# A change to a kernel

A Trainium2 kernel in raw Bass. Each change is traced through the code before it is run; then its result is given, and at the end why.

## The inputs

From the reference program:

~~~python
kernel_name = 'mk_cond_resid_d4_seqx_r2_0e01d8'
~~~

The reference program's inputs, by name, type and shape:

~~~text
x: float32 [128, 128, 512]
itok_B_0_7: int32 [128]
condB_deltat: float32 [128]
itok_B_0_63: int32 [128]
itok_B_0_8: int32 [128]
L0_cond_weight: float32 [8, 512, 512]
L0_cond_bias: float32 [8, 512]
L1_cond_amplitudes: float32 [64]
L1_cond_frequencies: float32 [64]
L2_cond_W: float32 [64, 512, 512]
L2_cond_b: float32 [64, 512]
L3_cond_W1: float32 [10, 512, 128]
L3_cond_b1: float32 [10, 128]
L3_cond_W2: float32 [10, 128, 512]
L3_cond_b2: float32 [10, 512]
L3_cond_gamma: float32 [10, 512]
L3_cond_beta: float32 [10, 512]
~~~

## The kernel

This version passes the check below.

~~~python
import concourse.bass as bass
from concourse import mybir
from contextlib import ExitStack
fp32 = mybir.dt.float32
fp32r = mybir.dt.float32r
i32 = mybir.dt.int32
ALU = mybir.AluOpType
ACT = mybir.ActivationFunctionType
LN_EPS = 1e-5
PI = 3.14159265358979
PI_BELOW = 3.1415925
TWO_PI = (6.28125, 1.9350051879882812e-3, 3.0199159819388e-7)
ROUND = 12582912.0
def conditioned_residual_stack(
    nc: bass.Bass,
    xT: bass.AP,
    subject: bass.AP,
    category: bass.AP,
    language: bass.AP,
    delta_t: bass.AP,
    W0T: bass.AP,
    b0: bass.AP,
    amp_tok: bass.AP,
    freq_tok: bass.AP,
    W2: bass.AP,
    b2: bass.AP,
    W1: bass.AP,
    b1T: bass.AP,
    Wup: bass.AP,
    bup: bass.AP,
    gamma: bass.AP,
    beta: bass.AP,
    out: bass.AP,
):
    B, P, C, N = xT.shape
    S, D = b0.shape
    K = b2.shape[0]
    L, A = b1T.shape[1], b1T.shape[0]
    U = 4
    SOON, LATER = 2 * U, B // 4
    YB = 4
    XB = 4
    LAST = B - 1
    WD = C * D
    ctx = ExitStack()
    with ctx:
        def sb(name, shape, dt=fp32):
            return ctx.enter_context(nc.sbuf_tensor(name, shape, dt))
        def pb(name, shape):
            return ctx.enter_context(nc.psum_tensor(name, shape, fp32))
        def sem(name):
            return ctx.enter_context(nc.semaphore(name))
        w1_sb = sb("w1_sb", [P, L * C * A])
        wup_sb = sb("wup_sb", [A, L * D])
        bup_sb = sb("bup_sb", [P, L * D])
        gamma_sb = sb("gamma_sb", [P, L * D])
        beta_sb = sb("beta_sb", [P, L * D])
        b1_sb = sb("b1_sb", [A, L])
        ident = sb("ident", [P, P])
        signed_swap = sb("signed_swap", [N, N])
        ids = sb("ids", [1, 5 * B], i32)
        cos1 = sb("cos1", [N, B])
        sin1 = sb("sin1", [N, B])
        eps = sb("eps", [N, 1])
        minus_half = sb("minus_half", [N, 1])
        w0_in = sb("w0_in", [P, WD])
        b0_in = sb("b0_in", [P, D])
        w0_hi = sb("w0_hi", [P, WD], fp32r)
        w0_lo = sb("w0_lo", [P, WD], fp32r)
        b0_sb = sb("b0_sb", [P, D])
        x_in = [sb(f"x_in{i}", [P, C * N]) for i in range(XB)]
        x_hi = sb("x_hi", [P, C * N], fp32r)
        x_lo = sb("x_lo", [P, C * N], fp32r)
        w2_in = [sb(f"w2_in{i}", [P, WD]) for i in range(2)]
        w2_hi = sb("w2_hi", [P, WD], fp32r)
        w2_lo = sb("w2_lo", [P, WD], fp32r)
        b2_in = [sb(f"b2_in{i}", [P, D]) for i in range(2)]
        x1 = sb("x1", [N, D])
        diag = sb("diag", [N, N])
        mix = sb("mix", [N, N])
        x2T_hi = sb("x2T_hi", [P, C * N], fp32r)
        x2T_lo = sb("x2T_lo", [P, C * N], fp32r)
        x3 = [sb(f"x3_{i}", [N, D]) for i in range(YB)]
        x3T = sb("x3T", [P, C * N])
        h = sb("h", [N, A])
        hT = sb("hT", [A, N])
        yb = [sb(f"yb{i}", [N, D]) for i in range(YB)]
        stats = sb("stats", [N, 6])
        mean_var = sb("mean_var", [N, 2])
        var_eps = sb("var_eps", [N, 1])
        rstd = sb("rstd", [N, 1])
        ps_l0 = pb("ps_l0", [N, D])
        ps_mix = pb("ps_mix", [P, C * N])
        ps_l2 = pb("ps_l2", [N, D])
        ps_x3T = pb("ps_x3T", [P, C * N])
        ps_h = pb("ps_h", [N, A])
        ps_hT = pb("ps_hT", [A, N])
        ps_up = pb("ps_up", [N, D])
        def column(n):
            return stats_cols[:, n:n + 1]
        stats_cols = sb("stats_cols", [P, 16])
        icols = stats_cols[:, 8:12].bitcast(i32)
        cols = stats_cols[:, 0:5]
        dt_col, amp_col, freq_col = (stats_cols[:, n:n + 1] for n in (5, 6, 7))
        key_col, rank = (stats_cols[:, n:n + 1] for n in (12, 13))
        irows = x3[0][:, 0:2 * B].bitcast(i32)
        place_row = x3[0][:, 2 * B:3 * B]
        subject_row = x3[0][:, 3 * B:4 * B]
        key_row = x3T[:, 0:B]
        compared = x3T[:, B:2 * B]
        same = x3T[:, 2 * B:3 * B]
        dt_wide = x3T[:, 3 * B:4 * B]
        onehot = h[:, :]
        ang, turns, angle_sin, angle_cos = (x1[:, n * B:(n + 1) * B] for n in range(4))
        dt_sb, power, sine, cosine = (x3[YB - 1][:, n * B:(n + 1) * B] for n in range(4))
        small_loaded = sem("small_loaded")
        w1_loaded = sem("w1_loaded")
        bup_loaded = sem("bup_loaded")
        wup_loaded = sem("wup_loaded")
        beta_loaded = sem("beta_loaded")
        gamma_loaded = sem("gamma_loaded")
        w0_loaded = sem("w0_loaded")
        x_loaded = [sem(f"x_loaded{i}") for i in range(XB)]
        w2_loaded = [sem(f"w2_loaded{i}") for i in range(2)]
        b2_loaded = [sem(f"b2_loaded{i}") for i in range(2)]
        out_stored = [sem(f"out_stored{i}") for i in range(YB)]
        zeroed = sem("zeroed")
        consts_made = sem("consts_made")
        places_made = sem("places_made")
        onehot_made = sem("onehot_made")
        sorted_done = sem("sorted_done")
        ids_made = sem("ids_made")
        dt_made = sem("dt_made")
        power_made = sem("power_made")
        chained = sem("chained")
        angles_reduced = sem("angles_reduced")
        trig_made = sem("trig_made")
        coef_made = sem("coef_made")
        w0_folded = sem("w0_folded")
        w0_hi_made = sem("w0_hi_made")
        w0_lo_made = sem("w0_lo_made")
        b0_made = sem("b0_made")
        x_hi_made = sem("x_hi_made")
        x_lo_made = sem("x_lo_made")
        l0_done = sem("l0_done")
        mix_done = sem("mix_done")
        l2_done = sem("l2_done")
        x3T_done = sem("x3T_done")
        h_done = sem("h_done")
        hT_done = sem("hT_done")
        up_done = sem("up_done")
        x1_made = sem("x1_made")
        diag_made = sem("diag_made")
        mix_made = sem("mix_made")
        x2T_hi_made = sem("x2T_hi_made")
        x2T_lo_made = sem("x2T_lo_made")
        w2_folded = sem("w2_folded")
        w2_hi_made = sem("w2_hi_made")
        w2_lo_made = sem("w2_lo_made")
        x3_made = sem("x3_made")
        x3T_made = sem("x3T_made")
        h_made = sem("h_made")
        hT_made = sem("hT_made")
        x3bias_made = sem("x3bias_made")
        x3beta_made = sem("x3beta_made")
        y_made = sem("y_made")
        stats_made = sem("stats_made")
        mean_made = sem("mean_made")
        var_eps_made = sem("var_eps_made")
        rstd_made = sem("rstd_made")
        scaled_made = sem("scaled_made")
        out_made = sem("out_made")
        block = ctx.enter_context(nc.Block())
        def sample_of(eng, s):
            return eng.value_load(ids[0:1, bass.ds(s, 1)], min_val=0, max_val=B - 1)
        def subject_of(eng, s):
            return eng.value_load(ids[0:1, bass.ds(B + s, 1)], min_val=0, max_val=S - 1)
        def category_of(eng, s):
            return eng.value_load(ids[0:1, bass.ds(2 * B + s, 1)], min_val=0, max_val=K - 1)
        def language_of(eng, s):
            return eng.value_load(ids[0:1, bass.ds(3 * B + s, 1)], min_val=0, max_val=L - 1)
        def is_first(eng, s):
            return eng.value_load(ids[0:1, bass.ds(4 * B + s, 1)], min_val=0, max_val=1)
        def diagonal_of(tile):
            return bass.AP(tile[:, :].tensor, 0, [[WD, P], [D + P, C], [1, P]])
        def loads_of(j, s, n):
            return (s - j) * (16 // n) + 16 * (j // n) + 16
        halves = (slice(0, WD // 2), slice(WD // 2, WD))
        def over_samples(step):
            def run(eng):
                for s in range(U):
                    step(s, s, s)
                with nc.Fori(U, B - 2 * U + 1, U, engines=[eng.engine]) as i:
                    for j in range(U):
                        step(i + j, U, j)
                for j in range(U):
                    step(B - U + j, B - U + j, j)
            return run
        @block.sync
        def _(sp):
            sp.dma_start(irows[:, B:2 * B], subject.partition_broadcast(P)).then_inc(small_loaded, 16)
            for n, ids_dram in enumerate((subject, category, language)):
                sp.dma_start(icols[:, n + 1:n + 2], ids_dram.rearrange("a b -> b a")).then_inc(small_loaded, 16)
            sp.dma_start(dt_col, delta_t.rearrange("a b -> b a")).then_inc(small_loaded, 16)
            sp.dma_start(amp_col, amp_tok).then_inc(small_loaded, 16)
            sp.dma_start(freq_col, freq_tok).then_inc(small_loaded, 16)
            sp.dma_start(w1_sb[:, :], W1.rearrange("p l c a -> p (l c a)")).then_inc(w1_loaded, 16)
            sp.dma_start(bup_sb[:, :], bup.rearrange("l d -> (l d)").partition_broadcast(P)).then_inc(bup_loaded, 16)
            sp.wait_ge(ids_made, 2)
            def load_w0(s, k):
                if k == 0:
                    sub = subject_of(sp, s)
                    sp.dma_start(w0_in[:, :], W0T[bass.ds(sub, 1)].rearrange("o p c d -> p (o c d)")).then_inc(w0_loaded, 16)
                    sp.dma_start(b0_in[:, :], b0[bass.ds(sub, 1)].rearrange("o d -> (o d)").partition_broadcast(P))\
                        .then_inc(w0_loaded, 16)
                    return
                sp.wait_ge(w0_lo_made, 2 * s)
                sp.wait_ge(b0_made, s)
                first = is_first(sp, s)
                sub = subject_of(sp, s)
                with sp.If(first):
                    sp.dma_start(w0_in[:, :], W0T[bass.ds(sub, 1)].rearrange("o p c d -> p (o c d)")).then_inc(w0_loaded, 16)
                    sp.dma_start(b0_in[:, :], b0[bass.ds(sub, 1)].rearrange("o d -> (o d)").partition_broadcast(P))\
                        .then_inc(w0_loaded, 16)
                with sp.Else():
                    sp.sem_inc(w0_loaded, 32)
            def load_x(s, k, j):
                if k >= XB:
                    sp.wait_ge(x_lo_made, s - XB + 1)
                sp.dma_start(x_in[j % XB][:, :], xT[bass.ds(sample_of(sp, s), 1)].rearrange("o p c n -> p (o c n)"))\
                    .then_inc(x_loaded[j % XB], 16)
            def load_w2(s, k, j):
                cat = category_of(sp, s)
                if k >= 2:
                    sp.wait_ge(w2_lo_made, 2 * s - 2)
                sp.dma_start(w2_in[j % 2][:, :], W2[bass.ds(cat, 1)].rearrange("o p c d -> p (o c d)"))\
                    .then_inc(w2_loaded[j % 2], 16)
            def load_b2(s, k, j):
                cat = category_of(sp, s)
                if k >= 2:
                    sp.wait_ge(x3_made, s - 1)
                sp.dma_start(b2_in[j % 2][:, :], b2[bass.ds(cat, 1)].rearrange("o d -> (o d)").partition_broadcast(P))\
                    .then_inc(b2_loaded[j % 2], 16)
            def store_out(s, j):
                sample = sample_of(sp, s)
                sp.wait_ge(out_made, s + 1)
                sp.dma_start(out[bass.ds(sample, 1)].rearrange("o n d -> n (o d)"), yb[j % YB][:, :])\
                    .then_inc(out_stored[j % YB], 16)
            load_x(0, 0, 0)
            load_w0(0, 0)
            load_w2(0, 0, 0)
            load_b2(0, 0, 0)
            load_x(1, 1, 1)
            load_w2(1, 1, 1)
            load_b2(1, 1, 1)
            load_x(2, 2, 2)
            load_w0(1, 1)
            sp.dma_start(beta_sb[:, :], beta.rearrange("l d -> (l d)").partition_broadcast(P)).then_inc(beta_loaded, 16)
            sp.dma_start(wup_sb[:, :], Wup.rearrange("p l d -> p (l d)")).then_inc(wup_loaded, 16)
            sp.dma_start(b1_sb[:, :], b1T).then_inc(wup_loaded, 16)
            load_x(3, 3, 3)
            load_w0(2, 2)
            sp.dma_start(gamma_sb[:, :], gamma.rearrange("l d -> (l d)").partition_broadcast(P)).then_inc(gamma_loaded, 16)
            def step(s, k, j):
                if k < LAST - 1:
                    load_w2(s + 2, k + 2, j + 2)
                if k >= 2:
                    store_out(s - 2, j - 2)
                if k < LAST - 1:
                    load_b2(s + 2, k + 2, j + 2)
                if k < LAST - 3:
                    load_x(s + 4, k + 4, j + 4)
                if k < LAST - 2:
                    load_w0(s + 3, k + 3)
            over_samples(step)(sp)
            for s in range(B - 2, B):
                store_out(s, s)
            for b in range(YB):
                sp.wait_ge(out_stored[b], 16 * (B // YB))
        @block.gpsimd
        def _(pool):
            pool.iota(icols[:, 0:1], pattern=[[0, 1]], base=0, channel_multiplier=1).then_inc(places_made, 1)
            pool.iota(irows[:, 0:B], pattern=[[1, B]], base=0, channel_multiplier=0).then_inc(places_made, 1)
            pool.memset(ident[:, :], 0.0).then_inc(zeroed, 1)
            pool.memset(signed_swap[:, :], 0.0).then_inc(zeroed, 1)
            pool.memset(minus_half[:, :], -0.5).then_inc(zeroed, 1)
            pool.memset(eps[:, :], LN_EPS).then_inc(zeroed, 1)
            pool.wait_ge(zeroed, 4)
            pool.affine_select(out=ident[:, :], in_=ident[:, :], compare_op=ALU.not_equal, fill=1.0,
                               base=0, pattern=[[-1, P]], channel_multiplier=1).then_inc(consts_made, 1)
            pairs = signed_swap[:, :].rearrange("p (f e) -> p e f", e=2)
            pool.affine_select(out=pairs[:, 1], in_=pairs[:, 1], compare_op=ALU.not_equal, fill=1.0,
                               base=0, pattern=[[-2, N // 2]], channel_multiplier=1).then_inc(consts_made, 1)
            pool.affine_select(out=pairs[:, 0], in_=pairs[:, 0], compare_op=ALU.not_equal, fill=-1.0,
                               base=-1, pattern=[[-2, N // 2]], channel_multiplier=1).then_inc(consts_made, 1)
            pool.wait_ge(dt_made, 1)
            for places in (slice(0, SOON), slice(SOON, LATER)):
                pool.tensor_tensor(power[:, places], amp_col.broadcast_to([N, places.stop - places.start]),
                                   dt_sb[:, places], ALU.pow).then_inc(power_made, 1)
            pool.wait_ge(consts_made, 3)
            def fold_w0(s, k):
                pool.wait_ge(w0_loaded, 32 * s + 32)
                if k == 0:
                    pool.tensor_tensor(diagonal_of(w0_in), diagonal_of(w0_in),
                                       ident[:, :].unsqueeze(1).broadcast_to([P, C, P]), ALU.add).then_inc(w0_folded, 1)
                    return
                first = is_first(pool, s)
                with pool.If(first):
                    pool.tensor_tensor(diagonal_of(w0_in), diagonal_of(w0_in),
                                       ident[:, :].unsqueeze(1).broadcast_to([P, C, P]), ALU.add).then_inc(w0_folded, 1)
                with pool.Else():
                    pool.sem_inc(w0_folded, 1)
            def fold_w2(s, k, j):
                pool.wait_ge(w2_loaded[j % 2], loads_of(j, s, 2))
                pool.tensor_tensor(diagonal_of(w2_in[j % 2]), diagonal_of(w2_in[j % 2]),
                                   ident[:, :].unsqueeze(1).broadcast_to([P, C, P]), ALU.add).then_inc(w2_folded, 1)
            def rest_of_x(s, k, j):
                pool.wait_ge(x_hi_made, s + 1)
                if k >= 1:
                    pool.wait_ge(l0_done, s)
                pool.tensor_tensor(x_lo[:, :], x_in[j % XB][:, :], x_hi[:, :].bitcast(fp32), ALU.subtract).then_inc(x_lo_made, 1)
            def inverse_deviation(s):
                pool.wait_ge(mean_made, s + 1)
                pool.tensor_tensor(var_eps[:, :], mean_var[:, 1:2], eps[:, :], ALU.add).then_inc(var_eps_made, 1)
                pool.wait_ge(var_eps_made, s + 1)
                pool.tensor_tensor(rstd[:, :], var_eps[:, :], minus_half[:, :], ALU.pow).then_inc(rstd_made, 1)
            pool.wait_ge(ids_made, 2)
            rest_of_x(0, 0, 0)
            fold_w0(0, 0)
            fold_w2(0, 0, 0)
            rest_of_x(1, 1, 1)
            fold_w0(1, 1)
            fold_w2(1, 1, 1)
            pool.tensor_tensor(power[:, LATER:], amp_col.broadcast_to([N, B - LATER]), dt_sb[:, LATER:], ALU.pow)\
                .then_inc(power_made, 1)
            pool.wait_ge(bup_loaded, 16)
            def step(s, k, j):
                def x_and_w2():
                    rest_of_x(s + 2, k + 2, j + 2)
                    fold_w2(s + 2, k + 2, j + 2)
                if k < LAST - 1:
                    fold_w0(s + 2, k + 2)
                if k < 2:
                    x_and_w2()
                lang = language_of(pool, s)
                if k >= YB:
                    pool.wait_ge(out_stored[j % YB], loads_of(j, s, YB) - 16)
                pool.wait_ge(x3_made, s + 1)
                pool.tensor_tensor(yb[j % YB][:, :], x3[j % YB][:, :], bup_sb[:, bass.ds(lang * D, D)], ALU.add)\
                    .then_inc(x3bias_made, 1)
                if k == 0:
                    pool.wait_ge(beta_loaded, 16)
                pool.wait_ge(x3T_done, s + 1)
                pool.wait_ge(x3bias_made, s + 1)
                pool.tensor_tensor(x3[j % YB][:, :], x3[j % YB][:, :], beta_sb[:, bass.ds(lang * D, D)], ALU.add)\
                    .then_inc(x3beta_made, 1)
                if 2 <= k < LAST - 1:
                    x_and_w2()
                if k >= 1:
                    inverse_deviation(s - 1)
            over_samples(step)(pool)
            inverse_deviation(LAST)
        @block.scalar
        def _(act):
            act.wait_ge(angles_reduced, 1)
            act.activation(sine, angle_sin, ACT.Sin).then_inc(trig_made, 1)
            act.wait_ge(angles_reduced, 2)
            act.activation(cosine, angle_cos, ACT.Sin).then_inc(trig_made, 1)
            act.wait_ge(coef_made, 2)
            act.wait_ge(consts_made, 3)
            def make_diag(s, k):
                if k >= 1:
                    act.wait_ge(mix_made, s)
                act.activation(diag[:, :], ident[:, :], ACT.Copy, scale=cos1[:, bass.ds(s, 1)])\
                    .then_inc(diag_made, 1)
            def round_x(s, k, j):
                act.wait_ge(x_loaded[j % XB], loads_of(j, s, XB))
                if k >= 1:
                    act.wait_ge(l0_done, s)
                act.activation(x_hi[:, :], x_in[j % XB][:, :], ACT.Copy).then_inc(x_hi_made, 1)
            def round_w0(s, k):
                act.wait_ge(w0_folded, s + 1)
                if k == 0:
                    for half in halves:
                        act.activation(w0_hi[:, half], w0_in[:, half], ACT.Copy).then_inc(w0_hi_made, 1)
                    return
                act.wait_ge(l0_done, s)
                first = is_first(act, s)
                with act.If(first):
                    for half in halves:
                        act.activation(w0_hi[:, half], w0_in[:, half], ACT.Copy).then_inc(w0_hi_made, 1)
                with act.Else():
                    act.sem_inc(w0_hi_made, 2)
            def round_w2(s, k, j, n):
                if n == 0:
                    act.wait_ge(w2_folded, s + 1)
                    if k >= 1:
                        act.wait_ge(l2_done, s)
                act.activation(w2_hi[:, halves[n]], w2_in[j % 2][:, halves[n]], ACT.Copy).then_inc(w2_hi_made, 1)
            def round_x2T(s, k):
                act.wait_ge(mix_done, s + 1)
                if k >= 1:
                    act.wait_ge(l2_done, s)
                act.activation(x2T_hi[:, :], ps_mix[:, :], ACT.Copy).then_inc(x2T_hi_made, 1)
            round_x(0, 0, 0)
            round_w0(0, 0)
            make_diag(0, 0)
            round_w2(0, 0, 0, 0)
            round_w2(0, 0, 0, 1)
            round_x(1, 1, 1)
            round_x2T(0, 0)
            round_w0(1, 1)
            make_diag(1, 1)
            act.wait_ge(wup_loaded, 32)
            def step(s, k, j):
                if k == U - 1:
                    act.wait_ge(coef_made, 4)
                if k < LAST:
                    round_w2(s + 1, k + 1, j + 1, 0)
                act.wait_ge(x3T_done, s + 1)
                if k >= 1:
                    act.wait_ge(h_done, s)
                act.activation(x3T[:, :], ps_x3T[:, :], ACT.Copy).then_inc(x3T_made, 1)
                if k < LAST:
                    round_w2(s + 1, k + 1, j + 1, 1)
                if k < LAST - 1:
                    round_x(s + 2, k + 2, j + 2)
                act.wait_ge(h_done, s + 1)
                if k >= 1:
                    act.wait_ge(hT_done, s)
                act.activation(h[:, :], ps_h[:, :], ACT.Copy).then_inc(h_made, 1)
                if k < LAST:
                    round_x2T(s + 1, k + 1)
                lang = language_of(act, s)
                act.wait_ge(hT_done, s + 1)
                if k >= 1:
                    act.wait_ge(up_done, s)
                act.activation(hT[:, :], ps_hT[:, :], ACT.Relu, bias=b1_sb[:, bass.ds(lang, 1)]).then_inc(hT_made, 1)
                if k < LAST - 1:
                    make_diag(s + 2, k + 2)
                    round_w0(s + 2, k + 2)
            over_samples(step)(act)
        @block.vector
        def _(dve):
            chain = [0]
            def link(ins):
                chain[0] += 1
                ins.then_inc(chained, 1)
                dve.wait_ge(chained, chain[0])
            dve.wait_ge(small_loaded, 16 * 7)
            dve.wait_ge(places_made, 2)
            link(dve.tensor_copy(cols[:, 0:4], icols[:, :]))
            link(dve.tensor_copy(place_row, irows[:, 0:B]))
            link(dve.tensor_copy(subject_row, irows[:, B:2 * B]))
            link(dve.scalar_tensor_tensor(out=key_row, in0=subject_row, scalar=float(B), in1=place_row,
                                          op0=ALU.mult, op1=ALU.add))
            link(dve.scalar_tensor_tensor(out=key_col, in0=cols[:, 1:2], scalar=float(B), in1=cols[:, 0:1],
                                          op0=ALU.mult, op1=ALU.add))
            link(dve.tensor_scalar(compared, key_row, key_col, None, ALU.is_lt))
            link(dve.tensor_reduce(rank, compared, mybir.AxisListType.X, ALU.add))
            dve.tensor_scalar(onehot, place_row, rank, None, ALU.is_equal).then_inc(onehot_made, 1)
            dve.tensor_copy(dt_wide, dt_col.broadcast_to([P, P])).then_inc(onehot_made, 1)
            link(dve.tensor_scalar(compared, place_row, cols[:, 0:1], None, ALU.is_lt))
            link(dve.tensor_scalar(same, subject_row, cols[:, 1:2], None, ALU.is_equal))
            link(dve.tensor_tensor(same, same, compared, ALU.mult))
            link(dve.tensor_reduce(rank, same, mybir.AxisListType.X, ALU.add))
            dve.tensor_scalar(cols[:, 4:5], rank, 0.0, None, ALU.is_equal).then_inc(onehot_made, 1)
            dve.wait_ge(sorted_done, 1)
            dve.tensor_copy(ids[:, 0:4 * B], ps_l0[0:1, :]).then_inc(ids_made, 1)
            dve.tensor_copy(ids[:, 4 * B:5 * B], ps_l2[0:1, 0:B]).then_inc(ids_made, 1)
            dve.tensor_copy(dt_sb, ps_mix[:, 0:B]).then_inc(dt_made, 1)
            dve.wait_ge(dt_made, 1)
            link(dve.tensor_scalar(ang, dt_sb, freq_col, None, ALU.mult))
            for red, shift in ((angle_sin, 0.0), (angle_cos, 0.25)):
                link(dve.tensor_scalar(turns, ang, 0.5 / PI, shift, ALU.mult, ALU.add))
                link(dve.tensor_scalar(turns, turns, ROUND, None, ALU.add))
                link(dve.tensor_scalar(turns, turns, ROUND, None, ALU.subtract))
                link(dve.scalar_tensor_tensor(out=red, in0=turns, scalar=-TWO_PI[0], in1=ang,
                                              op0=ALU.mult, op1=ALU.add))
                for part in TWO_PI[1:]:
                    link(dve.scalar_tensor_tensor(out=red, in0=turns, scalar=-part, in1=red,
                                                  op0=ALU.mult, op1=ALU.add))
                link(dve.tensor_scalar(red, red, shift * 2 * PI, None, ALU.add))
                dve.tensor_scalar(red, red, PI_BELOW, -PI_BELOW, ALU.min, ALU.max).then_inc(angles_reduced, 1)
            def coefficients(places):
                dve.tensor_tensor(sin1[:, places], power[:, places], sine[:, places], ALU.mult).then_inc(coef_made, 1)
                link(dve.tensor_tensor(cosine[:, places], power[:, places], cosine[:, places], ALU.mult))
                dve.tensor_scalar(cos1[:, places], cosine[:, places], 1.0, None, ALU.add).then_inc(coef_made, 1)
            dve.wait_ge(power_made, 1)
            dve.wait_ge(trig_made, 2)
            coefficients(slice(0, SOON))
            dve.wait_ge(coef_made, 2)
            dve.wait_ge(consts_made, 3)
            def make_mix(s, k):
                dve.wait_ge(diag_made, s + 1)
                if k >= 1:
                    dve.wait_ge(mix_done, s)
                dve.scalar_tensor_tensor(out=mix[:, :], in0=signed_swap[:, :], scalar=sin1[:, bass.ds(s, 1)],
                                         in1=diag[:, :], op0=ALU.mult, op1=ALU.add).then_inc(mix_made, 1)
            def split_w0():
                for half in halves:
                    dve.tensor_tensor(w0_lo[:, half], w0_in[:, half], w0_hi[:, half].bitcast(fp32),
                                      ALU.subtract).then_inc(w0_lo_made, 1)
                dve.tensor_copy(b0_sb[:, :], b0_in[:, :]).then_inc(b0_made, 1)
            def rest_of_w0(s, k):
                dve.wait_ge(w0_hi_made, 2 * s + 2)
                if k == 0:
                    split_w0()
                    return
                dve.wait_ge(l0_done, s)
                dve.wait_ge(x1_made, s)
                first = is_first(dve, s)
                with dve.If(first):
                    split_w0()
                with dve.Else():
                    dve.sem_inc(w0_lo_made, 2)
                    dve.sem_inc(b0_made, 1)
            def rest_of_w2(s, j, n):
                half = halves[n]
                dve.wait_ge(w2_hi_made, 2 * s + n + 1)
                dve.tensor_tensor(w2_lo[:, half], w2_in[j % 2][:, half], w2_hi[:, half].bitcast(fp32),
                                  ALU.subtract).then_inc(w2_lo_made, 1)
            def finish_l0(s, k):
                dve.wait_ge(b0_made, s + 1)
                dve.wait_ge(l0_done, s + 1)
                if k >= 1:
                    dve.wait_ge(mix_done, s)
                dve.tensor_tensor(x1[:, :], ps_l0[:, :], b0_sb[:, :], ALU.add).then_inc(x1_made, 1)
            def rest_of_x2T(s, k):
                dve.wait_ge(x2T_hi_made, s + 1)
                if k >= 1:
                    dve.wait_ge(l2_done, s)
                dve.tensor_tensor(x2T_lo[:, :], ps_mix[:, :], x2T_hi[:, :].bitcast(fp32), ALU.subtract)\
                    .then_inc(x2T_lo_made, 1)
            def finish_l2(s, k, j):
                dve.wait_ge(b2_loaded[j % 2], loads_of(j, s, 2))
                dve.wait_ge(l2_done, s + 1)
                dve.tensor_tensor(x3[j % YB][:, :], ps_l2[:, :], b2_in[j % 2][:, :], ALU.add).then_inc(x3_made, 1)
            def statistics(s, j):
                y = yb[j % YB]
                dve.wait_ge(up_done, s + 1)
                dve.wait_ge(x3bias_made, s + 1)
                dve.tensor_tensor(y[:, :], ps_up[:, :], y[:, :], ALU.add).then_inc(y_made, 1)
                dve.wait_ge(y_made, s + 1)
                dve.bn_stats(stats[:, :], y[:, :]).then_inc(stats_made, 1)
            def mean_and_variance(s):
                dve.wait_ge(coef_made, 2)
                dve.wait_ge(stats_made, s + 1)
                dve.bn_aggr(mean_var[:, :], stats[:, :]).then_inc(mean_made, 1)
            def centre(s, j):
                lang = language_of(dve, s)
                y = yb[j % YB]
                dve.wait_ge(mean_made, s + 1)
                dve.scalar_tensor_tensor(out=y[:, :], in0=y[:, :], scalar=mean_var[:, 0:1],
                                         in1=gamma_sb[:, bass.ds(lang * D, D)],
                                         op0=ALU.subtract, op1=ALU.mult).then_inc(scaled_made, 1)
            def finish_norm(s, j):
                y = yb[j % YB]
                dve.wait_ge(rstd_made, s + 1)
                dve.wait_ge(scaled_made, s + 1)
                dve.wait_ge(x3beta_made, s + 1)
                dve.scalar_tensor_tensor(out=y[:, :], in0=y[:, :], scalar=rstd[:, 0:1], in1=x3[j % YB][:, :],
                                         op0=ALU.mult, op1=ALU.add).then_inc(out_made, 1)
            rest_of_w0(0, 0)
            make_mix(0, 0)
            finish_l0(0, 0)
            rest_of_w2(0, 0, 0)
            rest_of_w2(0, 0, 1)
            rest_of_x2T(0, 0)
            rest_of_w0(1, 1)
            def step(s, k, j):
                if k == U - 1:
                    dve.wait_ge(power_made, 3)
                    coefficients(slice(SOON, B))
                    dve.wait_ge(coef_made, 4)
                finish_l2(s, k, j)
                if k == 2:
                    dve.wait_ge(gamma_loaded, 16)
                if k >= 2:
                    centre(s - 2, j - 2)
                if k < LAST:
                    make_mix(s + 1, k + 1)
                    rest_of_w2(s + 1, j + 1, 0)
                    finish_l0(s + 1, k + 1)
                    rest_of_w2(s + 1, j + 1, 1)
                if k >= 2:
                    finish_norm(s - 2, j - 2)
                if k < LAST:
                    rest_of_x2T(s + 1, k + 1)
                if k >= 1:
                    statistics(s - 1, j - 1)
                if k < LAST - 1:
                    rest_of_w0(s + 2, k + 2)
                if k >= 1:
                    mean_and_variance(s - 1)
            over_samples(step)(dve)
            centre(LAST - 1, LAST - 1)
            finish_norm(LAST - 1, LAST - 1)
            statistics(LAST, LAST)
            mean_and_variance(LAST)
            centre(LAST, LAST)
            finish_norm(LAST, LAST)
        @block.tensor
        def _(pe):
            pe.wait_ge(onehot_made, 3)
            for n in range(4):
                pe.matmul(ps_l0[0:1, n * B:(n + 1) * B], cols[:, n:n + 1], onehot, start=True, stop=True)
            pe.matmul(ps_l2[0:1, 0:B], cols[:, 4:5], onehot, start=True, stop=True)
            pe.matmul(ps_mix[:, 0:B], dt_wide, onehot, start=True, stop=True).then_inc(sorted_done, 1)
            pe.wait_ge(ids_made, 2)
            def l0(s, k, part):
                passes = [(x, w, c) for x, w in ((x_hi, w0_hi), (x_hi, w0_lo), (x_lo, w0_hi)) for c in range(C)]
                for n in range(part * 3 * C // 2, (part + 1) * 3 * C // 2):
                    x, w, c = passes[n]
                    if n == 0:
                        pe.wait_ge(x_hi_made, s + 1)
                        pe.wait_ge(w0_hi_made, 2 * s + 2)
                        if k >= 1:
                            pe.wait_ge(x1_made, s)
                    if n == C:
                        pe.wait_ge(w0_lo_made, 2 * s + 2)
                    if n == 2 * C:
                        pe.wait_ge(x_lo_made, s + 1)
                    mm = pe.matmul(ps_l0[:, :], x[:, c * N:(c + 1) * N], w[:, c * D:(c + 1) * D],
                                   start=(n == 0), stop=(n == 3 * C - 1))
                if part == 1:
                    mm.then_inc(l0_done, 1)
            def rotate(s, k):
                pe.wait_ge(x1_made, s + 1)
                pe.wait_ge(mix_made, s + 1)
                if k >= 1:
                    pe.wait_ge(x2T_lo_made, s)
                for c in range(C):
                    mm = pe.matmul(ps_mix[:, c * N:(c + 1) * N], x1[:, c * P:(c + 1) * P], mix[:, :],
                                   start=True, stop=True)
                mm.then_inc(mix_done, 1)
            def l2(s, k):
                pe.wait_ge(x2T_hi_made, s + 1)
                if k >= 1:
                    pe.wait_ge(x3_made, s)
                for n, (x, w) in enumerate(((x2T_hi, w2_hi), (x2T_hi, w2_lo), (x2T_lo, w2_hi))):
                    if n == 0:
                        pe.wait_ge(w2_hi_made, 2 * s + 2)
                    if n == 1:
                        pe.wait_ge(w2_lo_made, 2 * s + 2)
                    if n == 2:
                        pe.wait_ge(x2T_lo_made, s + 1)
                    for c in range(C):
                        mm = pe.matmul(ps_l2[:, :], x[:, c * N:(c + 1) * N], w[:, c * D:(c + 1) * D],
                                       start=(n == 0 and c == 0), stop=(n == 2 and c == C - 1))
                mm.then_inc(l2_done, 1)
            def transpose_x3(s, k, j):
                pe.wait_ge(x3_made, s + 1)
                if k >= 1:
                    pe.wait_ge(x3T_made, s)
                for c in range(C):
                    mm = pe.transpose(ps_x3T[:, c * N:(c + 1) * N], x3[j % YB][:, c * P:(c + 1) * P], ident[:, :])
                mm.then_inc(x3T_done, 1)
            def down(s, k):
                lang = language_of(pe, s)
                pe.wait_ge(x3T_made, s + 1)
                if k >= 1:
                    pe.wait_ge(h_made, s)
                for c in range(C):
                    mm = pe.matmul(ps_h[:, :], x3T[:, c * N:(c + 1) * N],
                                   w1_sb[:, bass.ds(lang * (C * A) + c * A, A)], start=(c == 0), stop=(c == C - 1))
                mm.then_inc(h_done, 1)
            def transpose_h(s, k):
                pe.wait_ge(h_made, s + 1)
                if k >= 1:
                    pe.wait_ge(hT_made, s)
                pe.transpose(ps_hT[:, :], h[:, :], ident[:, :]).then_inc(hT_done, 1)
            def up(s, k):
                lang = language_of(pe, s)
                pe.wait_ge(hT_made, s + 1)
                if k >= 1:
                    pe.wait_ge(y_made, s)
                pe.matmul(ps_up[:, :], hT[:, :], wup_sb[:, bass.ds(lang * D, D)], start=True, stop=True)\
                    .then_inc(up_done, 1)
            pe.wait_ge(dt_made, 1)
            pe.wait_ge(consts_made, 3)
            l0(0, 0, 0)
            l0(0, 0, 1)
            rotate(0, 0)
            l2(0, 0)
            def step(s, k, j):
                if k < LAST:
                    l0(s + 1, k + 1, 0)
                transpose_x3(s, k, j)
                if k < LAST:
                    l0(s + 1, k + 1, 1)
                if k == 0:
                    pe.wait_ge(w1_loaded, 16)
                down(s, k)
                if k < LAST:
                    rotate(s + 1, k + 1)
                transpose_h(s, k)
                if k == 1:
                    pe.wait_ge(wup_loaded, 32)
                if k >= 1:
                    up(s - 1, k - 1)
                if k < LAST:
                    l2(s + 1, k + 1)
            over_samples(step)(pe)
            up(LAST, LAST)
def kernel(**inputs):
    import numpy as _np
    import concourse.bacc as _bacc
    from concourse import mybir as _mybir
    from concourse.bass_utils import run_bass_kernel_spmd as _run
    a = {name: _np.asarray(v) for name, v in inputs.items()}
    x = a["x"]
    B, N, D = x.shape
    P = 128
    C = D // P
    def feature_major(w):
        n, _, cols = w.shape
        return w.reshape(n, C, P, cols).transpose(0, 2, 1, 3)
    arrays = {
        "xT": feature_major(x.transpose(0, 2, 1)),
        "subject": a["itok_B_0_7"].reshape(1, B),
        "category": a["itok_B_0_63"].reshape(1, B),
        "language": a["itok_B_0_8"].reshape(1, B),
        "delta_t": a["condB_deltat"].reshape(1, B),
        "W0T": feature_major(a["L0_cond_weight"].transpose(0, 2, 1)),
        "b0": a["L0_cond_bias"],
        "amp_tok": _np.repeat(a["L1_cond_amplitudes"], 2).reshape(N, 1),
        "freq_tok": _np.repeat(a["L1_cond_frequencies"], 2).reshape(N, 1),
        "W2": feature_major(a["L2_cond_W"]),
        "b2": a["L2_cond_b"],
        "W1": feature_major(a["L3_cond_W1"]).transpose(1, 0, 2, 3),
        "b1T": a["L3_cond_b1"].transpose(1, 0),
        "Wup": a["L3_cond_W2"].transpose(1, 0, 2),
        "bup": a["L3_cond_b2"],
        "gamma": a["L3_cond_gamma"],
        "beta": a["L3_cond_beta"],
    }
    nc = _bacc.Bacc("TRN2", target_bir_lowering=False, num_devices=1,
                     dynamic_dma_scratch_size=1024)
    args = []
    for name in arrays:
        arrays[name] = _np.ascontiguousarray(arrays[name])
        args.append(nc.dram_tensor(name, arrays[name].shape, _mybir.dt.from_np(arrays[name].dtype),
                                   kind="ExternalInput").ap())
    args.append(nc.dram_tensor("out", (B, N, D), fp32, kind="ExternalOutput").ap())
    conditioned_residual_stack(nc, *args)
    r = _run(nc, [arrays], core_ids=[0])
    return r.results[0]["out"]
~~~

## The check

Each version is built for the chip and then run in the instruction-level simulator with its race detector on. The run must end, and the outputs must be finite and agree with the reference within bounds. A version can fail by a data race, a semaphore race, a deadlock, NaN or inf, wrong values, a read of memory that it has not written, or a refusal by the build. The simulator fills memory that was never written with NaN and refuses most reads of bytes that still belong to an earlier tile.

## Change 1, to the kernel above

~~~diff
--- before.py
+++ after.py
@@ -58,7 +58,7 @@
         b1_sb = sb("b1_sb", [A, L])
         ident = sb("ident", [P, P])
         signed_swap = sb("signed_swap", [N, N])
-        ids = sb("ids", [1, 5 * B], i32)
+        ids = sb("ids", [1, 6 * B], i32)
         cos1 = sb("cos1", [N, B])
         sin1 = sb("sin1", [N, B])
         eps = sb("eps", [N, 1])
@@ -102,7 +102,7 @@
         icols = stats_cols[:, 8:12].bitcast(i32)
         cols = stats_cols[:, 0:5]
         dt_col, amp_col, freq_col = (stats_cols[:, n:n + 1] for n in (5, 6, 7))
-        key_col, rank = (stats_cols[:, n:n + 1] for n in (12, 13))
+        key_col, rank, earlier = (stats_cols[:, n:n + 1] for n in (12, 13, 14))
         irows = x3[0][:, 0:2 * B].bitcast(i32)
         place_row = x3[0][:, 2 * B:3 * B]
         subject_row = x3[0][:, 3 * B:4 * B]
@@ -111,6 +111,7 @@
         same = x3T[:, 2 * B:3 * B]
         dt_wide = x3T[:, 3 * B:4 * B]
         onehot = h[:, :]
+        reached = mix[:, :]
         ang, turns, angle_sin, angle_cos = (x1[:, n * B:(n + 1) * B] for n in range(4))
         dt_sb, power, sine, cosine = (x3[YB - 1][:, n * B:(n + 1) * B] for n in range(4))
         small_loaded = sem("small_loaded")
@@ -181,11 +182,14 @@
             return eng.value_load(ids[0:1, bass.ds(3 * B + s, 1)], min_val=0, max_val=L - 1)
         def is_first(eng, s):
             return eng.value_load(ids[0:1, bass.ds(4 * B + s, 1)], min_val=0, max_val=1)
+        def ordinal_of(eng, s):
+            return eng.value_load(ids[0:1, bass.ds(5 * B + s, 1)], min_val=1, max_val=S)
         def diagonal_of(tile):
             return bass.AP(tile[:, :].tensor, 0, [[WD, P], [D + P, C], [1, P]])
         def loads_of(j, s, n):
             return (s - j) * (16 // n) + 16 * (j // n) + 16
         halves = (slice(0, WD // 2), slice(WD // 2, WD))
+        row_halves = (slice(0, D // 2), slice(D // 2, D))
         def over_samples(step):
             def run(eng):
                 for s in range(U):
@@ -206,6 +210,8 @@
             sp.dma_start(freq_col, freq_tok).then_inc(small_loaded, 16)
             sp.dma_start(w1_sb[:, :], W1.rearrange("p l c a -> p (l c a)")).then_inc(w1_loaded, 16)
             sp.dma_start(bup_sb[:, :], bup.rearrange("l d -> (l d)").partition_broadcast(P)).then_inc(bup_loaded, 16)
+            sp.sem_inc(w0_lo_made, 2)
+            sp.sem_inc(b0_made, 1)
             sp.wait_ge(ids_made, 2)
             def load_w0(s, k):
                 if k == 0:
@@ -214,16 +220,15 @@
                     sp.dma_start(b0_in[:, :], b0[bass.ds(sub, 1)].rearrange("o d -> (o d)").partition_broadcast(P))\
                         .then_inc(w0_loaded, 16)
                     return
-                sp.wait_ge(w0_lo_made, 2 * s)
-                sp.wait_ge(b0_made, s)
                 first = is_first(sp, s)
                 sub = subject_of(sp, s)
+                ordinal = ordinal_of(sp, s)
                 with sp.If(first):
+                    sp.wait_ge(w0_lo_made, 2 * ordinal)
+                    sp.wait_ge(b0_made, ordinal)
                     sp.dma_start(w0_in[:, :], W0T[bass.ds(sub, 1)].rearrange("o p c d -> p (o c d)")).then_inc(w0_loaded, 16)
                     sp.dma_start(b0_in[:, :], b0[bass.ds(sub, 1)].rearrange("o d -> (o d)").partition_broadcast(P))\
                         .then_inc(w0_loaded, 16)
-                with sp.Else():
-                    sp.sem_inc(w0_loaded, 32)
             def load_x(s, k, j):
                 if k >= XB:
                     sp.wait_ge(x_lo_made, s - XB + 1)
@@ -299,17 +304,17 @@
                                    dt_sb[:, places], ALU.pow).then_inc(power_made, 1)
             pool.wait_ge(consts_made, 3)
             def fold_w0(s, k):
-                pool.wait_ge(w0_loaded, 32 * s + 32)
                 if k == 0:
+                    pool.wait_ge(w0_loaded, 32)
                     pool.tensor_tensor(diagonal_of(w0_in), diagonal_of(w0_in),
                                        ident[:, :].unsqueeze(1).broadcast_to([P, C, P]), ALU.add).then_inc(w0_folded, 1)
                     return
                 first = is_first(pool, s)
+                ordinal = ordinal_of(pool, s)
                 with pool.If(first):
+                    pool.wait_ge(w0_loaded, 32 * ordinal)
                     pool.tensor_tensor(diagonal_of(w0_in), diagonal_of(w0_in),
                                        ident[:, :].unsqueeze(1).broadcast_to([P, C, P]), ALU.add).then_inc(w0_folded, 1)
-                with pool.Else():
-                    pool.sem_inc(w0_folded, 1)
             def fold_w2(s, k, j):
                 pool.wait_ge(w2_loaded[j % 2], loads_of(j, s, 2))
                 pool.tensor_tensor(diagonal_of(w2_in[j % 2]), diagonal_of(w2_in[j % 2]),
@@ -379,18 +384,18 @@
                     act.wait_ge(l0_done, s)
                 act.activation(x_hi[:, :], x_in[j % XB][:, :], ACT.Copy).then_inc(x_hi_made, 1)
             def round_w0(s, k):
-                act.wait_ge(w0_folded, s + 1)
                 if k == 0:
+                    act.wait_ge(w0_folded, 1)
                     for half in halves:
                         act.activation(w0_hi[:, half], w0_in[:, half], ACT.Copy).then_inc(w0_hi_made, 1)
                     return
-                act.wait_ge(l0_done, s)
                 first = is_first(act, s)
+                ordinal = ordinal_of(act, s)
                 with act.If(first):
+                    act.wait_ge(w0_folded, ordinal)
+                    act.wait_ge(l0_done, s)
                     for half in halves:
                         act.activation(w0_hi[:, half], w0_in[:, half], ACT.Copy).then_inc(w0_hi_made, 1)
-                with act.Else():
-                    act.sem_inc(w0_hi_made, 2)
             def round_w2(s, k, j, n):
                 if n == 0:
                     act.wait_ge(w2_folded, s + 1)
@@ -401,7 +406,8 @@
                 act.wait_ge(mix_done, s + 1)
                 if k >= 1:
                     act.wait_ge(l2_done, s)
-                act.activation(x2T_hi[:, :], ps_mix[:, :], ACT.Copy).then_inc(x2T_hi_made, 1)
+                for half in row_halves:
+                    act.activation(x2T_hi[:, half], ps_mix[:, half], ACT.Copy).then_inc(x2T_hi_made, 1)
             round_x(0, 0, 0)
             round_w0(0, 0)
             make_diag(0, 0)
@@ -460,14 +466,15 @@
             link(dve.tensor_reduce(rank, compared, mybir.AxisListType.X, ALU.add))
             dve.tensor_scalar(onehot, place_row, rank, None, ALU.is_equal).then_inc(onehot_made, 1)
             dve.tensor_copy(dt_wide, dt_col.broadcast_to([P, P])).then_inc(onehot_made, 1)
+            dve.tensor_scalar(reached, place_row, rank, None, ALU.is_ge).then_inc(onehot_made, 1)
             link(dve.tensor_scalar(compared, place_row, cols[:, 0:1], None, ALU.is_lt))
             link(dve.tensor_scalar(same, subject_row, cols[:, 1:2], None, ALU.is_equal))
             link(dve.tensor_tensor(same, same, compared, ALU.mult))
-            link(dve.tensor_reduce(rank, same, mybir.AxisListType.X, ALU.add))
-            dve.tensor_scalar(cols[:, 4:5], rank, 0.0, None, ALU.is_equal).then_inc(onehot_made, 1)
+            link(dve.tensor_reduce(earlier, same, mybir.AxisListType.X, ALU.add))
+            dve.tensor_scalar(cols[:, 4:5], earlier, 0.0, None, ALU.is_equal).then_inc(onehot_made, 1)
             dve.wait_ge(sorted_done, 1)
             dve.tensor_copy(ids[:, 0:4 * B], ps_l0[0:1, :]).then_inc(ids_made, 1)
-            dve.tensor_copy(ids[:, 4 * B:5 * B], ps_l2[0:1, 0:B]).then_inc(ids_made, 1)
+            dve.tensor_copy(ids[:, 4 * B:6 * B], ps_l2[0:1, 0:2 * B]).then_inc(ids_made, 1)
             dve.tensor_copy(dt_sb, ps_mix[:, 0:B]).then_inc(dt_made, 1)
             dve.wait_ge(dt_made, 1)
             link(dve.tensor_scalar(ang, dt_sb, freq_col, None, ALU.mult))
@@ -503,31 +510,29 @@
                                       ALU.subtract).then_inc(w0_lo_made, 1)
                 dve.tensor_copy(b0_sb[:, :], b0_in[:, :]).then_inc(b0_made, 1)
             def rest_of_w0(s, k):
-                dve.wait_ge(w0_hi_made, 2 * s + 2)
                 if k == 0:
+                    dve.wait_ge(w0_hi_made, 2)
                     split_w0()
                     return
-                dve.wait_ge(l0_done, s)
-                dve.wait_ge(x1_made, s)
                 first = is_first(dve, s)
+                ordinal = ordinal_of(dve, s)
                 with dve.If(first):
+                    dve.wait_ge(l0_done, s)
+                    dve.wait_ge(w0_hi_made, 2 * ordinal)
                     split_w0()
-                with dve.Else():
-                    dve.sem_inc(w0_lo_made, 2)
-                    dve.sem_inc(b0_made, 1)
             def rest_of_w2(s, j, n):
                 half = halves[n]
                 dve.wait_ge(w2_hi_made, 2 * s + n + 1)
                 dve.tensor_tensor(w2_lo[:, half], w2_in[j % 2][:, half], w2_hi[:, half].bitcast(fp32),
                                   ALU.subtract).then_inc(w2_lo_made, 1)
             def finish_l0(s, k):
-                dve.wait_ge(b0_made, s + 1)
                 dve.wait_ge(l0_done, s + 1)
                 if k >= 1:
                     dve.wait_ge(mix_done, s)
-                dve.tensor_tensor(x1[:, :], ps_l0[:, :], b0_sb[:, :], ALU.add).then_inc(x1_made, 1)
+                for half in row_halves:
+                    dve.tensor_tensor(x1[:, half], ps_l0[:, half], b0_sb[:, half], ALU.add).then_inc(x1_made, 1)
             def rest_of_x2T(s, k):
-                dve.wait_ge(x2T_hi_made, s + 1)
+                dve.wait_ge(x2T_hi_made, 2 * s + 2)
                 if k >= 1:
                     dve.wait_ge(l2_done, s)
                 dve.tensor_tensor(x2T_lo[:, :], ps_mix[:, :], x2T_hi[:, :].bitcast(fp32), ALU.subtract)\
@@ -602,23 +607,26 @@
             finish_norm(LAST, LAST)
         @block.tensor
         def _(pe):
-            pe.wait_ge(onehot_made, 3)
+            pe.wait_ge(onehot_made, 4)
             for n in range(4):
                 pe.matmul(ps_l0[0:1, n * B:(n + 1) * B], cols[:, n:n + 1], onehot, start=True, stop=True)
             pe.matmul(ps_l2[0:1, 0:B], cols[:, 4:5], onehot, start=True, stop=True)
+            pe.matmul(ps_l2[0:1, B:2 * B], cols[:, 4:5], reached, start=True, stop=True)
             pe.matmul(ps_mix[:, 0:B], dt_wide, onehot, start=True, stop=True).then_inc(sorted_done, 1)
             pe.wait_ge(ids_made, 2)
             def l0(s, k, part):
+                ordinal = ordinal_of(pe, s) if part == 0 else None
                 passes = [(x, w, c) for x, w in ((x_hi, w0_hi), (x_hi, w0_lo), (x_lo, w0_hi)) for c in range(C)]
                 for n in range(part * 3 * C // 2, (part + 1) * 3 * C // 2):
                     x, w, c = passes[n]
                     if n == 0:
                         pe.wait_ge(x_hi_made, s + 1)
-                        pe.wait_ge(w0_hi_made, 2 * s + 2)
+                        pe.wait_ge(w0_hi_made, 2 * ordinal)
                         if k >= 1:
-                            pe.wait_ge(x1_made, s)
+                            pe.wait_ge(x1_made, 2 * s)
                     if n == C:
-                        pe.wait_ge(w0_lo_made, 2 * s + 2)
+                        pe.wait_ge(w0_lo_made, 2 * ordinal + 2)
+                        pe.wait_ge(b0_made, ordinal + 1)
                     if n == 2 * C:
                         pe.wait_ge(x_lo_made, s + 1)
                     mm = pe.matmul(ps_l0[:, :], x[:, c * N:(c + 1) * N], w[:, c * D:(c + 1) * D],
@@ -626,16 +634,16 @@
                 if part == 1:
                     mm.then_inc(l0_done, 1)
             def rotate(s, k):
-                pe.wait_ge(x1_made, s + 1)
                 pe.wait_ge(mix_made, s + 1)
                 if k >= 1:
                     pe.wait_ge(x2T_lo_made, s)
                 for c in range(C):
+                    if c in (0, C // 2):
+                        pe.wait_ge(x1_made, 2 * s + 1 + c // (C // 2))
                     mm = pe.matmul(ps_mix[:, c * N:(c + 1) * N], x1[:, c * P:(c + 1) * P], mix[:, :],
                                    start=True, stop=True)
                 mm.then_inc(mix_done, 1)
             def l2(s, k):
-                pe.wait_ge(x2T_hi_made, s + 1)
                 if k >= 1:
                     pe.wait_ge(x3_made, s)
                 for n, (x, w) in enumerate(((x2T_hi, w2_hi), (x2T_hi, w2_lo), (x2T_lo, w2_hi))):
@@ -646,6 +654,8 @@
                     if n == 2:
                         pe.wait_ge(x2T_lo_made, s + 1)
                     for c in range(C):
+                        if n == 0 and c in (0, C // 2):
+                            pe.wait_ge(x2T_hi_made, 2 * s + 1 + c // (C // 2))
                         mm = pe.matmul(ps_l2[:, :], x[:, c * N:(c + 1) * N], w[:, c * D:(c + 1) * D],
                                        start=(n == 0 and c == 0), stop=(n == 2 and c == C - 1))
                 mm.then_inc(l2_done, 1)
~~~

### Trace

1. Hunks in order.
- `ids` grows to `6 * B` int32.
- New column `earlier` is `stats_cols[:, 14:15]`.
- `reached` aliases `mix`.
- `ordinal_of` loads `ids[5B+s]`, range 1..S; `row_halves` splits D.
- SP pre-increments `w0_lo_made` by 2 and `b0_made` by 1.
- `load_w0`, `fold_w0`, `round_w0`: waits move inside `If(first)` and count by ordinal; the `Else` increments go.
- `round_x2T`: two ACT reads of `ps_mix`, so `x2T_hi_made` rises by 2 per sample.
- DVE prologue writes `reached` and `earlier`, copies `2*B` columns of `ps_l2`.
- `rest_of_w0`: ordinal wait; `dve.wait_ge(x1_made, s)` removed.
- `finish_l0`: `b0_made` wait removed; two halves, `x1_made` +2 per sample.
- `rest_of_x2T` waits `2*s+2`.
- PE: `onehot_made` 4, extra matmul into `ps_l2[0:1, B:2B]`; `l0`, `rotate`, `l2` waits recounted per half.

2. Shapes. `ps_l0[0:1, :]` is copied into `4*B` ids and `dt_wide` takes a `[P, P]` broadcast, so B = N = P = 128, D = 512, C = 4. `ps_l0` `[128, 512]` and `ps_mix` `[128, 512]` fp32 are 2 KiB per partition, one bank each. `row_halves` is 0:256 and 256:512, which fits `C*N = 512`.

3. Ordinal values. `reached[p, j] = (j >= rank[p])`; contracting with `cols[:, 4:5]` gives the number of first samples at sorted position ≤ j, so 1 at position 0, at most S. The second `start=True` in `ps_l2` clears bits, not data, and nothing accumulates. `reached` is written on DVE before PE reads it: four DVE increments meet `onehot_made` 4. `rank` was linked before its read and is no longer overwritten. `make_mix(0)` overwrites `mix` after DVE's `sorted_done` wait. Closed.

4. The w0 chain. After ordinal o is split, `w0_lo_made` = 2+2o and `b0_made` = 1+o. SP loading ordinal 2 waits for 4 and 2, the end of split 1. PE with ordinal 1 waits `w0_lo_made` 4, `b0_made` 2, `w0_hi_made` 2. `n == C` = 4 lies in part 0 (n = 0..5), so `ordinal` is defined there. Pool waits `32*o`, ACT waits `w0_folded` o and `l0_done` s. The counts agree for o = 1, 2 and 8. Can SP's pre-increment be confused with DVE's? DVE's first increment follows `w0_hi_made` 2, which follows `w0_loaded` 32, from DMAs SP issues after the pre-increments. Ordered.

5. Removed `b0_made` wait in `finish_l0`. PE waits `b0_made >= ordinal+1` inside `l0(s)`, and `finish_l0` waits `l0_done s+1`, so the write of `b0_sb` precedes its read. Closed through PE.

6. Removed `x1_made` wait in `rest_of_w0(s)`. `split_w0` writes `b0_sb`, last read by `finish_l0(s-1)` on DVE earlier in the same step. Does a semaphore chain order them? DVE waits `w0_hi_made 2*ordinal` from `round_w0(s)`. On ACT, in step s-2, `round_x2T(s-1)` comes earlier and waits `mix_done s`. That increment ends `rotate(s-1)`, which waited `x1_made` 2s at c = 2. For s = 1, ACT's prologue runs `round_x2T(0)` before `round_w0(1)`; same chain. For s = LAST, step 125 runs `round_x2T(126)` first. The write-after-read is ordered.

7. `rotate` with split waits. For s = 0: c = 0 waits `x1_made` 1, reads `x1[:, 0:128]`; c = 2 waits 2, reads `x1[:, 256:384]`. While c = 0, 1 run, DVE reads `ps_l0[:, 256:512]` and writes `x1[:, 256:512]`. PE writes `ps_mix`, another bank, and reads disjoint SBUF bytes. `l0(s+1)` waits `x1_made 2(s+1)` before rewriting `ps_l0`. `rotate(s+1)` rewriting `ps_mix` waits `x2T_lo_made s+1`, which follows `x2T_hi_made 2s+2`. No two engines meet in one bank.

8. `round_x2T` and `rest_of_x2T`. ACT reads `ps_mix` twice; DVE reads the same bank only after `x2T_hi_made 2s+2`, both halves done: 2 for s = 0, 256 for s = 127. ACT overwrites `x2T_hi` after `l2_done s`. Closed.

9. `l2` with split waits. The removed top wait returns inside the loop: n = 0, c = 0 waits `x2T_hi_made 2s+1`, reads `x2T_hi[:, 0:128]`; c = 2 waits 2s+2, reads 256:384. PE writes `ps_l2` after `x3_made s`, while ACT reads `ps_mix`. For s = 0, `ps_l2` is free after `ids_made` 2. Clean.

10. What else did the removed `Else` branches order? For non-first samples SP no longer waits on `w0_lo_made 2s`; `load_x` keeps `x_lo_made`, `load_w2` keeps `w2_lo_made`, `load_b2` keeps `x3_made`. Is `b2_in` or `x3` reuse touched? `finish_l2(s)` writes `x3[j%4]`, last read by `finish_norm(s-4)` on DVE and written by Pool before `x3beta_made`. Chain: `l2_done s+1`, after `x2T_lo_made s+1`, from a later DVE instruction, unchanged. Pool lost `w0_loaded 32s+32` for non-first samples. Its next writes have own waits: `yb` on `out_stored`, `x_lo` on `x_hi_made` and `l0_done`.

11. Pool's prologue write `power[:, LATER:]` reads `dt_sb` after `dt_made`; unaffected. `inverse_deviation(s-1)` writes `var_eps` and `rstd`, with `rstd` read by `finish_norm(s-2)` in DVE step s. It waits `mean_made s`, from `mean_and_variance(s-1)`, which waits `stats_made` and comes after `finish_norm(s-2)` in that step. Unchanged and independent of w0.

12. ACT lost `l0_done s` and `w0_folded` for non-first samples at the end of its step. The next ACT writes: `w2_hi` waits `w2_folded` and `l2_done`; `x_hi` waits `l0_done`. DVE lost `l0_done s` and `x1_made s` there; `mean_and_variance` needs neither. The DVE write of `w2_lo` for s+1 is ordered after `l2(s)` through `w2_hi_made`. PE's `w0_hi_made` for non-first samples only needs the split already made.

13. Deadlock for a first sample s+3 at SP step s: needs split of the previous ordinal, at the latest DVE step s (`rest_of_w0(s+2)`), the same point as the old `2*(s+3)` wait. Prologue `load_w0(2)` needs at most `rest_of_w0(1)`, as before. Pool, ACT and DVE waits are equal to or weaker than the old ones. No new cycle.

14. Semaphore races. `w0_hi_made`, `w0_folded` now have one producer each, and each ordinal's increments are gated by the previous ordinal's. `w0_loaded` is waited only at full multiples of 32, with the next load gated by the split. Waits now take loaded values inside `If` and in PE's loop, with one more register per unrolled step on every engine; the Trainium skill's Tile page calls registers "a relatively constrained resource", and whether the build accepts these waits and loads is open.

15. Weighing. No certain fault appears. The riskiest access is the `b0_sb` copy without `x1_made`, closed by `act.wait_ge(mix_done, s + 1)` ahead of `round_w0` and `pe.wait_ge(x1_made, 2*s + 2)` in `rotate`. Residual risks are register pressure at build and ordering of conditional increments. The forecast is a pass.

Verdict before the run: it passes the check (chance of passing: 70 in 100).

### Result

The version passed the check.

## Why change 1 passed

A near version failed with a data race:

~~~text
PsumBankConflict: PSUM bank conflict (core 0): Activation READ(ps_mix) and the earlier PE WRITE(ps_mix) both use PSUM bank 1, partitions 0-31, and nothing orders them: the earlier instruction is PE instruction #23 and engine Activation is only synchronized with PE instructions through #21.
Prior Instruction I-4260 :  PE Matmult out=[dt.float32@ps_mix_set+384:[[512, 128], [1, 128]]] in=[dt.float32@mix_set:[[128, 128], [1, 128]], dt.float32@x1_set+384:[[512, 128], [1, 128]]] start_tensor_calc=True stop_tensor_calc=True tile_size=(128, 128) tile_position=(0, 0)  update:S[mix_done]++1
[cut]
~~~

From that version to this one:

~~~diff
--- before.py
+++ after.py
@@ -404,8 +404,8 @@
                 act.activation(w2_hi[:, halves[n]], w2_in[j % 2][:, halves[n]], ACT.Copy).then_inc(w2_hi_made, 1)
             def round_x2T(s, k):
-                for n, half in enumerate(row_halves):
-                    act.wait_ge(mix_done, 2 * s + n + 1)
-                    if k >= 1 and n == 0:
-                        act.wait_ge(l2_done, s)
+                act.wait_ge(mix_done, s + 1)
+                if k >= 1:
+                    act.wait_ge(l2_done, s)
+                for half in row_halves:
                     act.activation(x2T_hi[:, half], ps_mix[:, half], ACT.Copy).then_inc(x2T_hi_made, 1)
             round_x(0, 0, 0)
@@ -502,5 +502,5 @@
                 dve.wait_ge(diag_made, s + 1)
                 if k >= 1:
-                    dve.wait_ge(mix_done, 2 * s)
+                    dve.wait_ge(mix_done, s)
                 dve.scalar_tensor_tensor(out=mix[:, :], in0=signed_swap[:, :], scalar=sin1[:, bass.ds(s, 1)],
                                          in1=diag[:, :], op0=ALU.mult, op1=ALU.add).then_inc(mix_made, 1)
@@ -529,5 +529,5 @@
                 dve.wait_ge(l0_done, s + 1)
                 if k >= 1:
-                    dve.wait_ge(mix_done, 2 * s)
+                    dve.wait_ge(mix_done, s)
                 for half in row_halves:
                     dve.tensor_tensor(x1[:, half], ps_l0[:, half], b0_sb[:, half], ALU.add).then_inc(x1_made, 1)
@@ -643,6 +643,5 @@
                     mm = pe.matmul(ps_mix[:, c * N:(c + 1) * N], x1[:, c * P:(c + 1) * P], mix[:, :],
                                    start=True, stop=True)
-                    if c in (C // 2 - 1, C - 1):
-                        mm.then_inc(mix_done, 1)
+                mm.then_inc(mix_done, 1)
             def l2(s, k):
                 if k >= 1:
~~~

The change halves two hand-overs between engines. Both end in SBUF: `x1` (DVE to PE, `x1_made`) and `x2T_hi` (ACT to PE, `x2T_hi_made`), where the halves are disjoint bytes. The step between them goes through `ps_mix`, `[P, C * N]` fp32, 512 values or 2 KiB per partition, one bank. The rule comes from the Trainium skill, "PSUM — Partial Sum Buffer": two engines on one bank and quadrant at once collide even on disjoint columns, so the guard goes by bank.

This version keeps one `mm.then_inc(mix_done, 1)` after the loop in `rotate`, and `act.wait_ge(mix_done, s + 1)` stands before both half reads, so ACT starts after the c = 3 matmul.

The near version also incremented at `C // 2 - 1` = 1 and waited `2 * s + n + 1`. ACT then read columns 0:256 after c = 1, unordered against c = 2 and 3. The message matches: I-4260 writes `ps_mix_set+384`, the c = 3 block, as PE instruction #23, while Activation is synchronized only through #21, two matmuls earlier, likely c = 1. Message and skill page agree; the skill page reports status 1004 and wrong reads on the chip (not run here).

The trace in hindsight. Steps 6 to 8 closed the `b0_sb` overwrite, the `x1` halves and DVE's read of `ps_mix`. One closure lacks its line: step 7 states "No two engines meet in one bank" without testing ACT's first half read against PE's remaining writes into `ps_mix`, the pair the near version broke. `act.wait_ge(mix_done, s + 1)` is used only in steps 6 and 15, for `b0_sb`. Step 14 left the builder's behaviour open; the run settles that the build accepts these register-valued waits and the extra loads, and that the simulator found no semaphore race with these inputs. It settles nothing about the chip.

To carry over. When a change splits a hand-over between engines into halves, check where each half lives: column halves of one PSUM bank still need the reader to wait for the last matmul into that bank, unless PE waits for that read before its next matmul into the bank, while disjoint SBUF halves can be released one at a time.
